# A change to a kernel

A Trainium2 kernel in raw Bass for eight cores. Each change is traced through the code before it is run; then its result is given, and at the end why.

## The inputs

From the reference program:

~~~python
kernel_name = 'mk_flamingo_gated_d2_seqx_r8_7cd373'
~~~

The reference program's inputs, by name, type and shape, before any split over the cores:

~~~text
x: float32 [4, 256, 256]
ctx_512: float32 [4, 256, 64]
g_xattn: float32 [2]
g_ffn: float32 [2]
L0_xattn_q_norm_w: float32 [256]
L0_xattn_k_norm_w: float32 [64]
L0_xattn_w_out: float32 [256, 256]
L0_ffn_w1: float32 [1024, 256]
L0_ffn_b1: float32 [1024]
L0_ffn_w2: float32 [256, 1024]
L0_ffn_b2: float32 [256]
L1_xattn_Wq: float32 [2048, 256]
L1_xattn_w_kc_q: float32 [16, 128, 192]
L1_xattn_w_kc_kv: float32 [16, 128, 64]
L1_xattn_W_qr: float32 [16, 192, 64]
L1_xattn_W_kr: float32 [16, 64, 64]
L1_xattn_Wo: float32 [256, 2048]
L1_ffn_router_w: float32 [64, 256]
L1_ffn_gate_up_proj: float32 [64, 128, 256]
L1_ffn_down_proj: float32 [64, 256, 64]
L1_ffn_shared_gate_w: float32 [64, 256]
L1_ffn_shared_up_w: float32 [64, 256]
L1_ffn_shared_down_w: float32 [256, 64]
L1_ffn_shared_expert_gate_w: float32 [1, 256]
~~~

## The kernel

This version passes the check below. Parts that the changes do not touch are left out, as marked.

~~~python
from contextlib import ExitStack
import numpy as np
import concourse.bass as bass
from concourse import mybir
ALU = mybir.AluOpType
ACT = mybir.ActivationFunctionType
AX = mybir.AxisListType
F32 = mybir.dt.float32
F32R = mybir.dt.float32r
BF16 = mybir.dt.bfloat16
P = 128
CORES = 8
SEQS, T, D = 4, 256, 256
HALVES = T // P
DC = 64
KD = D // P
KT = T // P
EPS = 1e-5
TINY = 1e-5
NEG = -1e30
ROUND = 12582912.0
QH, HD, GROUPS = 16, 16, 4
SETS = QH // GROUPS
STRIP = 2 * HD
HID = 1024
HK = HID // P
HALF = HID // 2
LH, LK, LQ, LR = 16, 128, 192, 64
HP = LH // 2
FCH = 2 * LQ // P
LHALF = LQ // 2
LREST = LHALF - DC
KEYW = 2 * P
FOLDW = (("wqr", KEYW), ("wkr", P), ("wkckv", 2 * DC), ("wo", 2 * D))
QUERYW = (("wq", 2 * D), ("wkcq", 2 * LQ))
E, EI, TOPK = 64, 64, 8
QUAD = 4
QUADS = E // QUAD
QI = QUAD * EI
GW = KD * 2 * QI
QW = GW + 2 * D
RAW_QUADS, OWN_QUADS, FOLD_QUADS = 2, 4, 6
HI_SLOTS = 9
AHEAD = 5
CHUNK = GW // 4
RW = E + 1
SHARED = (("router", KD * RW), ("gate_up", KD * 2 * EI), ("down", D))
PARAMS = (("b1", HID), ("b2", D))
KEYS_IN = (("ctx", KT * DC), ("kw", DC))
ROPE = (("cos0", HD), ("sin0", HD), ("cos0k", KT * HD), ("sin0k", KT * HD))
QUERIES_IN = (("g", 4), ("qw", D), *ROPE)
CONSTS = (("ident", P), ("causal", T), ("cosk", KT * DC), ("sink", KT * DC), ("cosq", FCH * P), ("sinq", FCH * P))
CONSTS_EARLY = P + T
def offsets(table):
    at, out = 0, {}
    for name, w in table:
        out[name] = (at, w)
        at += w
    return out, at
def pair_order(a):
    lo, hi = (a[:, n * LHALF:(n + 1) * LHALF] for n in range(2))
    own = [np.concatenate([lo[j, :DC], hi[j, :DC]]) for j in range(2)]
    return np.stack([*own, np.concatenate([lo[0, DC:], lo[1, DC:], hi[0, DC:], hi[1, DC:]])])
def shape_constants(half):
    f32 = np.float32
    tabs, width = offsets(CONSTS)
    ropes, rope_width = offsets(ROPE)
    c, rope = np.zeros((P, width), f32), np.zeros((P, rope_width), f32)
    def put(name, a):
        (at, w), into = (tabs[name], c) if name in tabs else (ropes[name], rope)
        into[:, at:at + w] = np.asarray(a, f32).reshape(P, w)
    t = np.arange(T, dtype=f32)
    mine = slice(half * P, (half + 1) * P)
    def angles(dim):
        inv = (f32(1.0) / f32(10000.0) ** (np.arange(0, dim, 2, dtype=f32) / f32(dim))).astype(f32)
        return (t[:, None] * inv[None, :]).astype(f32)
    def by_tile(a):
        return a.reshape(KT, P, -1).transpose(1, 0, 2)
    def signed(s):
        h = s.shape[-1] // 2
        return np.concatenate([-s[:, :h], s[:, h:]], -1)
    put("ident", np.eye(P))
    put("causal", np.where(t[None, :] <= t[mine, None], 0.0, NEG))
    a0 = np.concatenate([angles(HD)] * 2, -1)
    scale = f32(HD ** -0.5)
    put("cos0", np.cos(a0)[mine] * scale)
    put("sin0", signed(np.sin(a0))[mine] * scale)
    put("cos0k", by_tile(np.cos(a0)))
    put("sin0k", by_tile(signed(np.sin(a0))))
    ak = np.repeat(angles(DC), 2, -1)
    put("cosk", by_tile(np.cos(ak)))
    put("sink", by_tile(signed(np.sin(ak))))
    aq = np.repeat(angles(LQ), 2, -1)[mine]
    cos, sin = np.cos(aq), np.sin(aq)
    cross = np.concatenate([sin[:, LHALF:], -sin[:, :LHALF]], -1)
    for name, a in (("cosq", cos), ("sinq", cross)):
        put(name, pair_order(np.stack([a.T, a.T])).transpose(1, 0, 2))
    return c, rope
LAG = {"heads": 0, "split": 1, "queries": 1, "reduced": 2, "scores": 3, "sums": 3, "scaled": 4, "turned": 5, "values": 6, "output": 7}
PE_ORDER = ("heads", "turned", "scores", "queries", "folds", "output", "values", "reduced")
ACT_ORDER = ("heads", "folds", "split", "scores", "values", "reduced")
POOL_ORDER = ("scaled", "queries")
DVE_ORDER = ("turned", "scores", "queries", "sums")
PE_LAST = (("turned", 4), ("scores", 6), ("reduced", 7), ("values", 3), ("scores", 7), ("output", 2), ("turned", 5),
           ("values", 4), ("output", 3), ("turned", 6), ("values", 5), ("output", 4), ("turned", 7), ("values", 6),
           ("output", 5), ("values", 7), ("output", 6), ("output", 7))
ACT_LAST = (("split", 8), ("reduced", 7), ("scores", 6), ("values", 3), ("scores", 7), ("split", 9), ("values", 4),
            ("values", 5), ("values", 6), ("values", 7))
POOL_LAST = (("scaled", 5), ("low", 7), ("scaled", 6), ("scaled", 7), ("low", 8), ("low", 9))
DVE_LAST = (("turned", 4), ("scores", 6), ("scores", 7), ("sums", 6), ("turned", 5), ("sums", 7), ("turned", 6), ("turned", 7))
LAST = HP + 1
SPLIT_AT = {q - 1: q for q in range(AHEAD, QUADS)}
FOLD_KINDS = ("keys", "output")
FOLDS = HP * len(FOLD_KINDS)
FOLDED = {"scores": 2, "attn": 3, "norm": 6, "aT": 7, "h1": 11, "y": 13, "step 2": 15, "step 3": 16}
POINTS = list(FOLDED)
FOLD_BANK = (7, 6, 7, 3, 4, 5, 7, 6, 3, 7, 2, 0, 3, 0, 1, 4)
FOLD_BY_DVE = (0, 12)
TURNED_BANK = (4, 5, 0, 1)
WARM = {"start": 18, "scores": 1, "attn": 0, "norm": 0, "gelu": 3, "y": 0, "router": 3}
def folds_before(point):
    n = POINTS.index(point)
    return FOLDED[POINTS[n - 1]] if n else 0
def folds_by(dve, end):
    return sum((n in FOLD_BY_DVE) == dve for n in range(end))
def last_fold_in(bank, end=FOLDS):
    return max((n for n in range(end) if FOLD_BANK[n] == bank), default=None)
def heads_bank(p):
    return 3 if p == 1 else 7
def query_bank(p):
    return 5 if p in (1, 3) else 2
def reduced_bank(p):
    return 2 if p == HP - 1 else 6
def scores_pair(p):
    return 3 if p == HP - 1 else 0
def values_bank(p):
    return 2 if p == HP - 1 else 5
def last_user(bank_of, p):
    return max((n for n in range(p) if bank_of(n) == bank_of(p)), default=None)
def at_step(i, stage):
    p = i - LAG[stage]
    return (p,) if 0 <= p < HP else ()
def in_order(stages, i):
    return [(stage, p) for stage in stages for p in at_step(i, stage)]
class OwnSteps:
    def __init__(self, eng, sem):
        self.eng, self.sem, self.n = eng, sem, 0
    def __call__(self, ins):
        self.n += 1
        ins.then_inc(self.sem, 1)
        self.eng.wait_ge(self.sem, self.n)
def flamingo_core(nc, x, keys_in, queries_in, consts, params, wout, w1, w2, fold_w, query_w, shared, experts, out):
    tabs, CONSTW = offsets(CONSTS)
    pars, PARW = offsets(PARAMS)
    kins, KINW = offsets(KEYS_IN)
    qins, QINW = offsets(QUERIES_IN)
    fws, FW = offsets(FOLDW)
    qws, QRW = offsets(QUERYW)
    shas, SHW = offsets(SHARED)
    with ExitStack() as stack:
        def sb(name, shape, dt=F32):
            return stack.enter_context(nc.sbuf_tensor(name, shape, dt))
        def sem(name):
            return stack.enter_context(nc.semaphore(name))
        pair_bank = [stack.enter_context(nc.psum_tensor(f"pair_bank{i}", [P, 2, 512], F32)) for i in range(4)]
        bank = [pair_bank[i // 2][:, i % 2, :] for i in range(8)]
        with ExitStack() as room:
            def rsb(name, shape, dt=F32):
                return room.enter_context(nc.sbuf_tensor(name, shape, dt))
            w_raw, ternary = rsb("w_raw", [P, 2, KD * HID]), rsb("ternary", [P, 2 * KD * HID], BF16)
            fold_raw, query_raw = rsb("fold_raw", [P, FOLD_QUADS * QW]), rsb("query_raw", [P, HP * QRW])
            own_quads = rsb("own_quads", [P, OWN_QUADS * QW])
            qk_room, mout = rsb("qk_room", [P, 3 * GW]), rsb("mout", [P, HP, D])
            qk = qk_room[:, 0:HP * KEYW].rearrange("p (h c) -> p h c", h=HP)
        w_low, w_high = sb("w_low", [P, RAW_QUADS * QW], F32R), sb("w_high", [P, 3 * KD * HID - RAW_QUADS * QW], F32R)
        fold_low, query_low = sb("fold_low", [P, FOLD_QUADS * QW], F32R), sb("query_low", [P, HP * QRW], F32R)
        own_low = sb("own_low", [P, OWN_QUADS * QW], F32R)
        qk_high, mout_high = sb("qk_high", [P, 3 * GW], F32R), sb("mout_high", [P, HP * D], F32R)
        x_sb, kin, qin = sb("x_sb", [P, D]), sb("kin", [P, KINW]), sb("qin", [P, QINW])
        ctx_sb = kin[:, 0:KT * DC].rearrange("p (i d) -> p i d", d=DC)
        c_sb, par = sb("c_sb", [P, CONSTW]), sb("par", [P, PARW])
        tg = sb("tg", [P, 4])
        stats, mv = sb("stats", [P, 6]), sb("mv", [P, 2])
        var_eps, rstd, minus_rstd, x_sum, sq_sum = (sb(n, [P, 1]) for n in ("var_eps", "rstd", "minus_rstd", "x_sum", "sq_sum"))
        minus_half, squares = sb("minus_half", [P, 1]), sb("squares", [P, D])
        xn = sb("xn", [P, D])
        filler = sb("filler", [P, 2 * T], BF16)
        ones = sb("ones", [P, P])
        table_warm = sb("table_warm", [P, 8])
        def const(name):
            at, w = tabs[name]
            return c_sb[:, at:at + w]
        def param(name):
            for table, room in ((pars, par), (kins, kin), (qins, qin)):
                if name in table:
                    at, w = table[name]
                    return room[:, at:at + w]
        ident = const("ident")
        probs_all = sb("probs_all", [P, 4, 2 * T])
        probs = [probs_all[:, s].rearrange("p (j t) -> p j t", j=2) for s in range(4)]
        probsT_all = sb("probsT_all", [P, 4, 2, KT, P])
        probsT = [probsT_all[:, s] for s in range(4)]
        set_probs = [probs_all[:, 2 * n:2 * n + 2].rearrange("p s (j t) -> p (s j) t", t=T) for n in range(2)]
        set_probsT = [probsT_all[:, 2 * n:2 * n + 2].rearrange("p s j k t -> p (s j) k t") for n in range(2)]
        negmax = sb("negmax", [P, QH])
        w1q = ternary[:, 0:KD * HID].rearrange("p (k n) -> p k n", k=KD)
        w2q = ternary[:, KD * HID:].rearrange("p (k n) -> p k n", k=HK)
        w_abs = sb("w_abs", [P, 4])
        w_mean, w_scale = sb("w_mean", [P, 2]), sb("w_scale", [P, 2])
        unround, rounding = sb("unround", [P, 1]), sb("rounding", [P, 1])
        spread = sb("spread", [P, P])
        w2_gain, b2_gain = sb("w2_gain", [P, 1]), sb("b2_gain", [P, D])
        kvtmp = sb("kvtmp", [P, KT, DC])
        kv_r = sb("kv_r", [P, KT, 2 * DC])
        keys_c = sb("keys_c", [P, T])
        sh_sb = sb("sh_sb", [P, SHW])
        def lat(p, name):
            room, table, width = (fold_raw, fws, FW) if name in fws else (query_raw, qws, QRW)
            at, w = table[name]
            return room[:, p * width + at:p * width + at + w]
        quad_rooms = ((own_quads[:], own_low[:], OWN_QUADS), (w_raw[:].rearrange("p n w -> p (n w)"), w_low[:], RAW_QUADS),
                      (fold_raw[:], fold_low[:], FOLD_QUADS), (query_raw[:], query_low[:], QUADS))
        def quad_place(q, part):
            for *room, count in quad_rooms:
                if q < count:
                    return room[part][:, q * QW:(q + 1) * QW]
                q -= count
        def quad(q):
            return quad_place(q, 0)
        def quad_lo(q):
            return quad_place(q, 1)
        def spare_columns(n):
            return mout[:, n:n + 2].rearrange("p h c -> p (h c)")
        def sha(name):
            at, w = shas[name]
            return sh_sb[:, at:at + w]
        with ExitStack() as room:
            def rsb(name, shape, dt=F32):
                return room.enter_context(nc.sbuf_tensor(name, shape, dt))
            ksq, kn, kr, ktmp = (rsb(n, [P, KT, DC]) for n in ("ksq", "kn", "kr", "ktmp"))
            rkr, rk = rsb("rkr", [P, 1 + KT]), rsb("rk", [P, 1 + KT])
            qrot, qtmp = rsb("qrot", [P, QH, HD]), rsb("qtmp", [P, QH, HD])
# ... lines 243 to 278 left out
        def quad_hi(q):
            return hi_slots[q % HI_SLOTS]
        def split_chunks(q):
            return 4 * min(q + 1, AHEAD)
        def split_low(eng, q, lo, hi):
            return eng.tensor_tensor(quad_lo(q)[:, lo:hi], quad(q)[:, lo:hi], quad_hi(q).bitcast(F32)[:, lo:hi],
                                     ALU.subtract)
        def across(a, n):
            return a.unsqueeze(1).broadcast_to([P, n, a.shape[-1]])
# ... lines 288 to 334 left out
            def fold_weights(p):
                sp.dma_start(fold_raw[:, p * FW:(p + 1) * FW], fold_w[p]).then_inc(fold_in[p], 16)
# ... lines 337 to 379 left out
            for lo, other in ((0, hw), (hw, 0)):
                last = nc.gpsimd.tensor_tensor(grouped(ktmp)[:, :, :, lo:lo + hw], grouped(kn)[:, :, :, other:other + hw],
                                               by_group(s0k[:, :, lo:lo + hw]), ALU.mult)
            own(last)
            own(nc.gpsimd.tensor_tensor(kr[:], kr[:], ktmp[:], ALU.add))
            g.wait_ge(strips_zero, 1)
            g.wait_ge(k_root, 1)
            for i in range(KT):
                nc.gpsimd.tensor_scalar(k_strips[:, i, :, 0:HD], grouped(kr)[:, i], rk[:, 1 + i:2 + i], 0.0, ALU.mult, ALU.add
                                        ).then_inc(kr_ready, 1)
            own(nc.gpsimd.memset(v_strips[:], 0.0))
            own(nc.gpsimd.memset(one_strips[:], 0.0))
            for n in range(2):
                nc.gpsimd.tensor_copy(v_strips[:, :, n, :, n * HD:(n + 1) * HD], ctx_sb.rearrange("p i (g d) -> p i g d", d=HD)
                                      ).then_inc(v_ready, 1)
                nc.gpsimd.memset(one_strips[:, n, n * HD:(n + 1) * HD], 1.0).then_inc(v_ready, 1)
            nc.gpsimd.memset(unround[:], -ROUND).then_inc(unround_ready, 1)
            nc.gpsimd.memset(rounding[:], ROUND).then_inc(unround_ready, 1)
            def half_absolutes(dst, raw, spare):
                own(nc.gpsimd.tensor_scalar(dst, raw, 0.0, -NEG, ALU.max, ALU.min))
                own(nc.gpsimd.tensor_scalar(spare, raw, 0.5, 1.0, ALU.mult, ALU.mult))
                own(nc.gpsimd.tensor_tensor(dst, dst, spare, ALU.subtract))
            def fold_half(columns):
                w = columns.shape[-1] // 2
                return nc.gpsimd.tensor_tensor(columns[:, 0:w], columns[:, 0:w], columns[:, w:], ALU.add)
            def inverse_deviation(sum_ready, root_ready):
                g.wait_ge(sum_ready, 1)
                own(nc.gpsimd.tensor_scalar(var_eps[:], sq_sum[:], 1.0 / D, D * D * EPS, ALU.mult, ALU.add))
                last = nc.gpsimd.tensor_tensor(rstd[:], var_eps[:], minus_half[:], ALU.pow)
                last.then_inc(root_ready, 1)
            q = HID // 2
            g.wait_ge(w1_in, 16)
            half_absolutes(spare_columns(4), w_raw[:, 0, 2 * q:3 * q], spare_columns(6))
            half_absolutes(spare_columns(6), w_raw[:, 0, 3 * q:4 * q], spare_columns(2))
            own(nc.gpsimd.tensor_tensor(spare_columns(4), spare_columns(4), spare_columns(6), ALU.add))
            fold_half(spare_columns(4)).then_inc(w_folded, 1)
            g.wait_ge(w2_in, 16)
            half_absolutes(spare_columns(6), w_raw[:, 1, 3 * q:4 * q], spare_columns(2))
            fold_half(spare_columns(6)).then_inc(w_folded, 1)
            g.wait_ge(w_scale_ready, 1)
            for n in range(KD):
                cols = w_raw[:, 0, n * HID:(n + 1) * HID]
                nc.gpsimd.tensor_scalar(cols, cols, w_scale[:, 0:1], ROUND, ALU.mult, ALU.add).then_inc(w_rounded, 1)
            inverse_deviation(b_var, b_root)
            g.wait_ge(par_in, 16)
            g.wait_ge(tg_ready, 1)
            own(nc.gpsimd.tensor_tensor(b2_gain[:], param("b2"), tg[:, 2:3].broadcast_to([P, D]), ALU.mult))
            g.wait_ge(w_scale_ready, 2)
            nc.gpsimd.tensor_scalar(w_raw[:, 1], w_raw[:, 1], w_scale[:, 1:2], ROUND, ALU.mult, ALU.add).then_inc(w_rounded, 1)
            g.wait_ge(x1_done, 1)
            nc.gpsimd.tensor_tensor(x_biased[:], x_sb[:], b2_gain[:], ALU.add).then_inc(x_biased_ready, 1)
            g.wait_ge(c2_in, 16)
            half = DC // 2
            cosk = const("cosk").rearrange("p (i d) -> p i d", d=DC)
            sink = const("sink").rearrange("p (i d) -> p i d", d=DC)
            for lo, other in ((0, half), (half, 0)):
                nc.gpsimd.tensor_tensor(kvtmp[:, :, lo:lo + half], ctx_sb[:, :, other:other + half],
                                        sink[:, :, lo:lo + half], ALU.mult)
            own(nc.gpsimd.tensor_tensor(kv_r[:, :, 0:DC], ctx_sb, cosk, ALU.mult))
            own(nc.gpsimd.tensor_tensor(kv_r[:, :, 0:DC], kv_r[:, :, 0:DC], kvtmp[:], ALU.add))
            nc.gpsimd.tensor_copy(kv_r[:, :, DC:2 * DC], kv_r[:, :, 0:DC]).then_inc(kv_ready, 1)
            g.wait_ge(c_var, 1)
            own(nc.gpsimd.tensor_scalar(var_eps[:], sq_sum[:], 1.0 / D, D * D * EPS, ALU.mult, ALU.add))
            own(nc.gpsimd.tensor_tensor(rstd[:], var_eps[:], minus_half[:], ALU.pow))
            nc.gpsimd.tensor_scalar(spread[:], ident, rstd[:], 0.0, ALU.mult, ALU.add).then_inc(spread_ready, 1)
            def low_of_half(n):
                g.wait_ge(e_hi_ready, n + 1)
                for c in range(2 * (n % 2), 2 * (n % 2) + 2):
                    split_low(nc.gpsimd, n // 2, c * CHUNK, (c + 1) * CHUNK).then_inc(e_lo_pool, 1)
            def add_turned(p):
                if p < HP - 1:
                    g.wait_ge(lq_turned, p + 1)
                    nc.gpsimd.tensor_tensor(own_cos[p % 2][:], own_cos[p % 2][:], partner_sin[p % 2][:], ALU.add
                                            ).then_inc(roped, 1)
            def scale_probs(p):
                g.wait_ge(linv_ready, p + 1)
                for j in range(2):
                    h = 2 * p + j
                    last = nc.gpsimd.tensor_scalar(probs[p % 4][:, j], probs[p % 4][:, j], linv[:, h:h + 1], 0.0,
                                                   ALU.mult, ALU.add)
                last.then_inc(lscaled, 1)
            stages_pool = {"queries": add_turned, "scaled": scale_probs, "low": low_of_half}
            for i in range(LAST):
                for stage, p in in_order(POOL_ORDER, i):
                    stages_pool[stage](p)
                if i >= 2:
                    low_of_half(i - 2)
            for stage, p in POOL_LAST:
                stages_pool[stage](p)
            inverse_deviation(d_var, d_root)
            g.wait_ge(d_root, 1)
            nc.gpsimd.tensor_scalar(minus_rstd[:], rstd[:], -1.0, 0.0, ALU.mult, ALU.add).then_inc(d_root, 1)
        def root(act, var_ready, root_ready):
            act.wait_ge(var_ready, 1)
            nc.scalar.activation(rstd[:], var_eps[:], ACT.Sqrt).then_inc(root_ready, 1)
        warmed = []
        def warm(func):
            n = len(warmed)
            warmed.append(func)
            nc.scalar.activation(table_warm[:, n:n + 1], ones[:, 0:1], func)
        def evacuated(s):
            return s // 2 + 1
        def nums_place(c):
            return bank[6 if c == 0 else 3][:, 0:P]
        def sums_place(c):
            return bank[6 if c == 0 else 0][:, P:2 * P]
        def fold_home(n):
            p, kind = n // len(FOLD_KINDS), FOLD_KINDS[n % len(FOLD_KINDS)]
            home = {"keys": qk, "output": mout}[kind][:, p]
            return home, bank[FOLD_BANK[n]][:, 0:home.shape[-1]]
        def folds_at(point, dve):
            return [n for n in range(folds_before(point), FOLDED[point]) if (n in FOLD_BY_DVE) == dve]
        @block.scalar
        def _(act):
            own = OwnSteps(act, act_own)
            act.dma_start(kin[:], keys_in).then_inc(kin_in, 16)
            act.dma_start(c_sb[:, 0:P], consts[:, 0:P]).then_inc(ident_in, 16)
            act.wait_ge(ones_ready, 2)
            warm(ACT.Sqrt)
            act.wait_ge(a_var, 1)
            nc.scalar.activation(rk[:, 0:1], rkr[:, 0:1], ACT.Sqrt).then_inc(a_root, 1)
            act.wait_ge(k_var, 1)
            nc.scalar.activation(rk[:, 1:], rkr[:, 1:], ACT.Sqrt).then_inc(k_root, 1)
            act.wait_ge(qin_in, 16)
            nc.scalar.activation(tg[:], param("g"), ACT.Tanh).then_inc(tg_ready, 1)
            def copy_folds(point):
                for n in folds_at(point, False):
                    act.wait_ge(folded, n + 1)
                    home, src = fold_home(n)
                    nc.scalar.copy(home, src).then_inc(fold_act, 1)
            act.wait_ge(kT_ready, 1)
            nc.scalar.copy(keysT[:], bank[4][:, 0:T]).then_inc(keysT_sb, 1)
            act.wait_ge(qT_ready, 2)
            nc.scalar.copy(qT[:, 2:4].rearrange("p s t -> p (s t)"), bank[6][:, 0:2 * P]).then_inc(qT_sb_act, 1)
            def exps(s):
                if s >= 2:
                    act.wait_ge(pT_ready, 2 * (s - 1))
                for g in range(GROUPS):
                    at = GROUPS * s + g
                    act.wait_ge(negmax_ready, at + 1)
                    nc.scalar.activation(set_probs[s % 2][:, g], masked[s % 2][:, g], ACT.Exp, bias=negmax[:, at:at + 1],
                                         scale=-1.0).then_inc(exp_done, 1)
            def evacuate_pT(s):
                act.wait_ge(pT_ready, 2 * s + 2)
                if s >= 2:
                    act.wait_ge(pv_done, s - 1)
                nc.scalar.copy(set_probsT[s % 2][:, 2:4].rearrange("p g k t -> p (g k t)"), bank[5]).then_inc(pT_sb_act, 1)
            def absolutes(n):
                act.wait_ge(w1_in, 16)
                cols = (HID, 3 * HID // 2)[n]
                spare = qk[:, 2:].rearrange("p h c -> p (h c)")[:, 0:cols]
                if n > 0:
                    act.wait_ge(w2_in, 16)
                    act.wait_ge(w_abs_act, n)
                nc.scalar.activation(spare, w_raw[:, n, 0:cols], ACT.Abs, accum_out=w_abs[:, 2 * n:2 * n + 1]
                                     ).then_inc(w_abs_act, 1)
            for s in range(SETS + 1):
                if s < SETS:
                    exps(s)
                if s == 0:
                    copy_folds("scores")
                if s == SETS:
                    absolutes(0)
                if s >= 1:
                    evacuate_pT(s - 1)
            absolutes(1)
            copy_folds("attn")
            def signs(n, rounded, lo, hi):
                act.wait_ge(w_rounded, rounded)
                return nc.scalar.activation(ternary[:, n * KD * HID + lo:n * KD * HID + hi], w_raw[:, n, lo:hi], ACT.Sign,
                                            bias=unround[:])
            warm(ACT.Gelu)
            def squared(ready, done):
                act.wait_ge(ready, 1)
                nc.scalar.activation(squares[:], xn[:], ACT.Square, accum_out=sq_sum[:]).then_inc(done, 1)
            act.wait_ge(unround_ready, 2)
            signs(0, 1, 0, HID).then_inc(wq_ready, 1)
            squared(xb_ready, b_var)
            signs(0, 2, HID, KD * HID).then_inc(wq_ready, 1)
            act.wait_ge(w_abs_act, 2)
            copy_folds("norm")
            copy_folds("aT")
            for n in range(2):
                act.wait_ge(pre_ready, n + 1)
                nc.scalar.activation(hid[:, n], pre[:, n], ACT.Gelu).then_inc(gelu_done, 1)
            signs(1, KD + 1, 0, KD * HID).then_inc(wq_ready, 1)
            copy_folds("h1")
            for n in range(2):
                act.wait_ge(hT_turned, 2 * n + 2)
                nc.scalar.activation(hqT[:, n, D:2 * D], bank[TURNED_BANK[2 * n + 1]][:, 0:D], ACT.Copy, bias=-ROUND
                                     ).then_inc(hqT_act, 1)
            act.wait_ge(kvT_ready, 1)
            nc.scalar.copy(keys_c[:], bank[1][:, 0:T]).then_inc(keys_c_sb, 1)
            squared(xc_ready, c_var)
            act.wait_ge(hT_ready, 2)
            nc.scalar.copy(hT[:, 1], bank[5][:, 0:P]).then_inc(hT_act, 1)
            copy_folds("y")
            warm(ACT.Exp)
            def exps_c(p):
                act.wait_ge(lneg_ready, p + 1)
                if p >= 4:
                    act.wait_ge(lpT_ready, p - 3)
                for j in range(2):
                    h = 2 * p + j
                    last = nc.scalar.activation(probs[p % 4][:, j], pair_bank[scores_pair(p)][:, j, 0:T], ACT.Exp, bias=lneg[:, h:h + 1],
                                                accum_out=lsum[:, h:h + 1])
                last.then_inc(lexp_done, 1)
            def evacuate_heads(p):
                act.wait_ge(heads_ready, p + 1)
                if p >= 2:
                    act.wait_ge(lq_ready, p - 1)
                nc.scalar.copy(q_heads[p % 2][:].rearrange("p j t -> p (j t)"), bank[heads_bank(p)][:, 0:2 * P]).then_inc(heads_sb, 1)
            def evacuate_q(p):
                act.wait_ge(qr_ready, p + 1)
                if p >= 2:
                    act.wait_ge(ls_ready, p - 1)
                nc.scalar.copy(q_pair[p % 2][:], bank[reduced_bank(p)][:, 0:P]).then_inc(q_pair_sb, 1)
            def evacuate_ctx(p):
                act.wait_ge(lpv_done, p + 1)
                if p >= 2:
                    act.wait_ge(lout_done, p - 1)
                nc.scalar.copy(ctxT[p % 2][:], bank[values_bank(p)][:, 0:P]).then_inc(ctxT_sb, 1)
            def split_high(q, half):
                act.wait_ge(e_in[q], 16)
                if 5 <= q < 7:
                    act.wait_ge(qr_ready, HP)
                if 7 <= q < HI_SLOTS:
                    act.wait_ge(lout_done, HP)
                if q >= HI_SLOTS:
                    act.wait_ge(gate_ready, q - HI_SLOTS + 2)
                cols = slice(half * GW // 2, (half + 1) * GW // 2)
                nc.scalar.copy(quad_hi(q)[:, cols], quad(q)[:, cols]).then_inc(e_hi_ready, 1)
            stages_act = {"heads": evacuate_heads, "scores": exps_c, "values": evacuate_ctx, "reduced": evacuate_q}
            stages_act["split"] = lambda n: split_high(*divmod(n, 2))
            for i in range(LAST):
                for stage in ACT_ORDER:
                    if stage == "folds":
                        if f"step {i}" in FOLDED:
                            copy_folds(f"step {i}")
                    else:
                        for p in at_step(i, stage):
                            stages_act[stage](p)
            for stage, p in ACT_LAST:
                stages_act[stage](p)
            act.wait_ge(xd_ready, 1)
            nc.scalar.activation(squares[:], xn[:], ACT.Square, accum_out=sq_sum[:]).then_inc(d_var, 1)
            act.wait_ge(hTd_ready, 2)
            nc.scalar.copy(hT[:, 1], bank[4][:, 0:P]).then_inc(hTd_act, 1)
            act.wait_ge(hTd_dve, 1)
            act.wait_ge(hTd_act, 1)
            nc.scalar.copy(hT_hi[:].rearrange("p k t -> p (k t)"), hT[:].rearrange("p k t -> p (k t)")).then_inc(hT_hi_ready, 1)
            act.wait_ge(rmax_ready, 1)
            nc.scalar.activation(rexp[:], bank[6][:, 0:E], ACT.Exp, bias=rmax[:, 0:1], scale=rstd[:]).then_inc(rexp_done, 1)
            act.wait_ge(d_root, 2)
            nc.scalar.activation(sgate[:], bank[6][:, E:RW], ACT.Exp, scale=minus_rstd[:]).then_inc(sgate_done, 1)
            warm(ACT.Silu)
            def gates(n):
                act.wait_ge(gate_ready, n + 1)
                if n >= 2:
                    act.wait_ge(act_ready, n - 1)
                w = EI if n == 0 else QI
                nc.scalar.activation(silu[n % 2][:, 0:w], bank[n % 4][:, 0:w], ACT.Silu, scale=rstd[:]).then_inc(silu_done, 1)
            def evacuate_act(n):
                act.wait_ge(actT_ready, n + 1)
                src = bank[4 + n % 2]
                if n == 0:
                    nc.scalar.copy(actT_shared[:], src[0:EI, 0:P]).then_inc(actT_sb, 1)
                else:
                    if n >= 3:
                        act.wait_ge(down_done, n - 1)
                    nc.scalar.copy(actT[n % 2][:].rearrange("p c t -> p (c t)"), src[:, 0:2 * P]).then_inc(actT_sb, 1)
            for n in range(QUADS + 1):
                if n == 2:
                    gates(n)
                if n >= 2:
                    evacuate_act(n - 2)
                if n in SPLIT_AT:
                    split_high(SPLIT_AT[n], 0)
                if n != 2:
                    gates(n)
                if n in SPLIT_AT:
                    split_high(SPLIT_AT[n], 1)
            for n in range(QUADS - 1, QUADS + 1):
                evacuate_act(n)
        @block.tensor
        def _(pe):
            def fold_keys(p, dst):
                for f in range(KEYW // P):
                    last = nc.tensor.matmul(dst[:, f * P:(f + 1) * P], lat(p, "wqr")[:, f * P:(f + 1) * P],
                                            lat(p, "wkr"), start=True, stop=True)
                return last
            def fold_output(p, dst):
                wkckv = lat(p, "wkckv").rearrange("p (j d) -> p j d", j=2)
                wo = lat(p, "wo").rearrange("p (j d) -> p j d", j=2)
                for j in range(2):
                    last = nc.tensor.matmul(dst[j * DC:(j + 1) * DC], wkckv[:, j], wo[:, j], start=True, stop=True)
                return last
            def copied_out(b, end=FOLDS):
                n = last_fold_in(b, end)
                if n is not None:
                    copy_done(n)
            def copy_done(n):
                by_dve = n in FOLD_BY_DVE
                pe.wait_ge(fold_dve if by_dve else fold_act, folds_by(by_dve, n + 1))
            def folds(point):
                for n in range(folds_before(point), FOLDED[point]):
                    p, kind = n // len(FOLD_KINDS), FOLD_KINDS[n % len(FOLD_KINDS)]
                    pe.wait_ge(fold_in[p], 16)
                    if FOLD_BANK[n] == 3:
                        pe.wait_ge(oT_sb, KD)
                    if FOLD_BANK[n] == 6 and point == "scores":
                        pe.wait_ge(qT_sb_act, 1)
                    elif FOLD_BANK[n] == 6:
                        pe.wait_ge(aT_sb, 1)
                    if FOLD_BANK[n] in (4, 5) and point == "norm":
                        pe.wait_ge(pT_sb_dve, SETS)
                        pe.wait_ge(pT_sb_act, SETS)
                    elif FOLD_BANK[n] == 4:
                        pe.wait_ge(tables_ready, 1)
                    if FOLD_BANK[n] == 0:
                        pe.wait_ge(hqT_dve, 2)
                    if FOLD_BANK[n] == 1:
                        pe.wait_ge(keys_c_sb, 1)
                    if FOLD_BANK[n] == 2:
                        pe.wait_ge(w_scale_ready, 2)
                    copied_out(FOLD_BANK[n], n)
                    {"keys": fold_keys, "output": fold_output}[kind](p, fold_home(n)[1]).then_inc(folded, 1)
            def keep_clock(count, free_bank):
                for _ in range(count):
                    nc.tensor.matmul(free_bank, filler[:, 0:P], filler[:], start=True, stop=True)
# ... lines 710 to 717 left out
            for s in range(SETS):
                last = nc.tensor.transpose(bank[5 + s // 2][:, s % 2 * P:(s % 2 + 1) * P],
                                           q_strips[:, s].rearrange("p g d -> p (g d)"), ident)
                if s % 2 == 1:
                    last.then_inc(qT_ready, 1)
            strip = lambda g: slice(g * STRIP, (g + 1) * STRIP)
            def scores(s):
                if s == 0:
                    pe.wait_ge(keysT_sb, 1)
                    pe.wait_ge(qT_sb_dve, 1)
                else:
                    pe.wait_ge(negmax_ready, GROUPS * s)
                if s == 2:
                    pe.wait_ge(qT_sb_act, 1)
                for g in range(GROUPS):
                    last = nc.tensor.matmul(bank[g][:, 0:T], qT[strip(g), s], keysT[strip(g)], start=True, stop=True)
                last.then_inc(scores_ready, 1)
            def turn_probs(s, half):
                if s >= 1:
                    pe.wait_ge((pT_sb_dve, pT_sb_act)[half], s)
                dst = bank[4 + half].rearrange("p (j k t) -> p j k t", j=2, k=KT)
                for j in range(2):
                    g = 2 * half + j
                    pe.wait_ge(exp_done, GROUPS * s + g + 1)
                    for k in range(KT):
                        last = nc.tensor.transpose(dst[:, j, k], set_probs[s % 2][:, g, k * P:(k + 1) * P], ident)
                last.then_inc(pT_ready, 1)
# ... lines 745 to 763 left out
            def values(s):
                for part in range(2):
                    sums_or_values(s, part)
# ... lines 767 to 770 left out
            def weight_sum(n):
                pe.wait_ge(ones_ready, 2)
                pe.wait_ge(w_abs_act, n + 1)
                pe.wait_ge(w_abs_dve, n + 1)
                if n == 0:
                    pe.wait_ge(negmax_ready, QH)
                else:
                    pe.wait_ge(w_scale_ready, 1)
                for i, at in enumerate((2 * n, 2 * n + 1, 2 * n + 1)):
                    last = nc.tensor.matmul(bank[2][:, n:n + 1], ones[:], w_abs[:, at:at + 1], start=(i == 0), stop=(i == 2))
                last.then_inc(w_sum_ready, 1)
# ... lines 782 to 813 left out
            for k in range(KD):
                pe.wait_ge(wq_ready, k + 1)
                for n in range(2):
                    last = nc.tensor.matmul(bank[n], aT[:, k], w1q[:, k, n * HALF:(n + 1) * HALF],
                                            start=(k == 0), stop=(k == KD - 1))
                    if k == KD - 1:
                        last.then_inc(h1_ready, 1)
            folds("h1")
            pe.wait_ge(pre_ready, 2)
            keep_clock(WARM["gelu"], bank[0])
            for bank_next in (4, 5):
                copied_out(bank_next, FOLDED["h1"])
            pe.wait_ge(pre_ready, 2)
            for quarter in range(4):
                n, at = divmod(quarter, 2)
                pe.wait_ge(h_rnd_ready, n + 1)
                for c in range(2):
                    cols = slice((2 * at + c) * P, (2 * at + c + 1) * P)
                    last = nc.tensor.transpose(bank[TURNED_BANK[quarter]][:, c * P:(c + 1) * P], h_rnd[:, n, cols], ident)
                last.then_inc(hT_turned, 1)
            pe.wait_ge(wq_ready, KD + 1)
            copied_out(2, FOLDED["h1"])
            for c in range(HK):
                if c % 2 == 0:
# ... lines 838 to 851 left out
            def spread_deviations():
                pe.wait_ge(spread_ready, 1)
                nc.tensor.matmul(bank[4][:, 0:P], ones[:], spread[:], start=True, stop=True).then_inc(deviations, 1)
            def heads(p):
# ... lines 856 to 860 left out
                else:
                    if p == 1:
                        copied_out(3, FOLDED["y"])
                    before = last_user(heads_bank, p)
                    if before is not None:
                        pe.wait_ge(heads_sb, before + 1)
                wq = lat(p, "wq").rearrange("p (k j l) -> p k j l", k=KD, j=2)
# ... lines 868 to 872 left out
            def queries(p):
                pe.wait_ge(heads_sb, p + 1)
                before = last_user(query_bank, p)
                if before is not None:
                    pe.wait_ge(lq_turned, before + 1)
                elif p == 1:
# ... lines 879 to 884 left out
                for c in range(4):
                    rows = slice(c * LREST, (c + 1) * LREST)
                    last = nc.tensor.matmul(dst[rows, 2 * P:3 * P], w[:, 2 * P + c * LREST:2 * P + (c + 1) * LREST], q[:, c % 2],
                                            start=True, stop=True)
                last.then_inc(lq_ready, 1)
            def reduced(p):
# ... lines 891 to 900 left out
                for j in range(2):
                    nc.tensor.matmul(dst[j * DC:(j + 1) * DC, 0:P], qk[:, p, j * DC:(j + 1) * DC], own_cos[p % 2][:, j],
                                     start=True, stop=False, skip_group_check=True)
                nc.tensor.matmul(dst[:, 0:P], qk[:, p, P:2 * P], own_cos[p % 2][:, 2], start=False, stop=True,
                                 skip_group_check=True).then_inc(qr_ready, 1)
            def scores_c(p):
# ... lines 907 to 915 left out
                for j in range(2):
                    rows = slice(j * DC, (j + 1) * DC)
                    last = nc.tensor.matmul(pair_bank[scores_pair(p)][:, j, 0:T], q_pair[p % 2][rows], keys_c[rows], start=True, stop=True)
                last.then_inc(ls_ready, 1)
            def turn_probs_c(p):
                pe.wait_ge(lscaled, p + 1)
                if p >= 1:
                    pe.wait_ge(lpT_sb, p)
                else:
                    copied_out(4)
                dst = bank[4].rearrange("p (j k t) -> p j k t", j=2, k=KT)
                for j in range(2):
                    for k in range(KT):
                        last = nc.tensor.transpose(dst[:, j, k], probs[p % 4][:, j, k * P:(k + 1) * P], ident)
                last.then_inc(lpT_ready, 1)
# ... lines 931 to 943 left out
            def output(p):
                pe.wait_ge(ctxT_sb, p + 1)
                copy_done(len(FOLD_KINDS) * p + 1)
                if p == 0:
                    copied_out(3)
                nc.tensor.matmul(bank[3][:, 0:D], ctxT[p % 2][:], mout[:, p], start=(p == 0), stop=(p == HP - 1)
                                 ).then_inc(lout_done, 1)
# ... lines 951 to 999 left out
            def turn_act(n):
                pe.wait_ge(act_ready, n + 1)
                dst = bank[4 + n % 2]
                if n == 0:
                    last = nc.tensor.transpose(dst[0:EI, 0:P], act_w[0][:, 0:EI], ident)
                else:
                    if n >= 2:
                        pe.wait_ge(actT_sb, n - 1)
                    for c in range(2):
                        last = nc.tensor.transpose(dst[:, c * P:(c + 1) * P], act_w[n % 2][:, c * P:(c + 1) * P], ident)
                last.then_inc(actT_ready, 1)
            def down(n):
                acc = bank[7][:, 0:D]
                pe.wait_ge(actT_sb, n + 1)
                if n == 0:
                    nc.tensor.matmul(acc, actT_shared[:], sha("down")[0:EI], start=True, stop=False).then_inc(down_done, 1)
                    return
                for c in range(2):
                    at = GW + c * D
                    last = nc.tensor.matmul(acc, actT[n % 2][:, c], quad(n - 1)[:, at:at + D], start=False,
                                            stop=(n == QUADS and c == 1))
                last.then_inc(down_done, 1)
# ... lines 1022 to 1033 left out
        def statistics(own, var_ready):
            own(nc.vector.bn_stats(stats[:], x_sb[:]))
            own(nc.vector.bn_aggr(mv[:], stats[:]))
            nc.vector.tensor_scalar(var_eps[:], mv[:, 1:2], EPS, None, ALU.add).then_inc(var_ready, 1)
        def normalised(own, dve, root_ready, done):
            dve.wait_ge(root_ready, 1)
            own(nc.vector.reciprocal(rstd[:], rstd[:]))
            nc.vector.tensor_scalar(xn[:], x_sb[:], mv[:, 0:1], rstd[:], ALU.subtract, ALU.mult).then_inc(done, 1)
        @block.vector
        def _(dve):
# ... lines 1044 to 1071 left out
            def maxima(s):
                dve.wait_ge(scores_ready, s + 1)
                if s == 0:
                    dve.wait_ge(causal_in, 16)
                if s >= 2:
                    dve.wait_ge(exp_done, GROUPS * (s - 1))
                for g in range(GROUPS):
                    at = GROUPS * s + g
                    nc.vector.tensor_tensor_reduce(masked[s % 2][:, g], bank[g][:, 0:T], const("causal"), -1.0, -NEG,
                                                   ALU.add, ALU.min, accum_out=negmax[:, at:at + 1]).then_inc(negmax_ready, 1)
            def evacuate_pT(s):
                dve.wait_ge(pT_ready, 2 * s + 1)
                if s >= 2:
                    dve.wait_ge(pv_done, s - 1)
                nc.vector.tensor_copy(set_probsT[s % 2][:, 0:2].rearrange("p g k t -> p (g k t)"), bank[4]).then_inc(pT_sb_dve, 1)
            def normalise_sets(c):
                if c == 0:
                    dve.wait_ge(pv_done, 2)
                dve.wait_ge(sums_ready, c + 1)
                own(nc.vector.reciprocal(psum_inv[:], sums_place(c)))
                dve.wait_ge(pv_done, 2 * c + 2)
                nc.vector.tensor_tensor(oT[:, c], nums_place(c), psum_inv[:], ALU.mult).then_inc(oT_sb, 1)
            def copy_folds(point):
                for n in folds_at(point, True):
                    dve.wait_ge(folded, n + 1)
                    home, src = fold_home(n)
                    nc.vector.tensor_copy(home, src).then_inc(fold_dve, 1)
            def sum_absolutes(n):
                dve.wait_ge(w_folded, n + 1)
                nc.vector.tensor_reduce(w_abs[:, 2 * n + 1:2 * n + 2], spare_columns((4, 6)[n])[:, 0:D], AX.X, ALU.add
                                        ).then_inc(w_abs_dve, 1)
            def weight_scale(n):
                dve.wait_ge(w_sum_ready, n + 1)
                own(nc.vector.tensor_scalar(w_mean[:, n:n + 1], bank[2][:, n:n + 1], 1.0 / (D * HID), TINY, ALU.mult, ALU.max))
                nc.vector.reciprocal(w_scale[:, n:n + 1], w_mean[:, n:n + 1]).then_inc(w_scale_ready, 1)
            maxima(0)
            copy_folds("scores")
            for s in range(SETS):
                if s + 1 < SETS:
# ... lines 1111 to 1121 left out
            def centred(done):
                nc.vector.scalar_tensor_tensor(out=xn[:], in0=x_sb[:], scalar=float(D), in1=x_sum[:].broadcast_to([P, D]),
                                               op0=ALU.mult, op1=ALU.subtract).then_inc(done, 1)
# ... lines 1125 to 1133 left out
            dve.wait_ge(aT_ready, 1)
            nc.vector.tensor_scalar(aT[:].rearrange("p k t -> p (k t)"), bank[6][:, 0:D], -ROUND, None, ALU.add
                                    ).then_inc(aT_sb, 1)
            weight_scale(1)
# ... lines 1138 to 1147 left out
            own(nc.vector.tensor_reduce(hmax2[:, 0:1], hid[:, 0], AX.X, ALU.max, apply_absolute_value=True))
            own(nc.vector.tensor_scalar(hmax2[:, 0:1], hmax2[:, 0:1], TINY, None, ALU.max))
            dve.wait_ge(gelu_done, 2)
            own(nc.vector.tensor_reduce(hmax2[:, 1:2], hid[:, 1], AX.X, ALU.max, apply_absolute_value=True))
# ... lines 1152 to 1155 left out
            for n in range(2):
                dve.wait_ge(hT_turned, 2 * n + 1)
                nc.vector.tensor_scalar(hqT[:, n, 0:D], bank[TURNED_BANK[2 * n]][:, 0:D], -ROUND, None, ALU.add).then_inc(hqT_dve, 1)
            own(nc.vector.tensor_scalar(w2_gain[:], w_mean[:, 1:2], tg[:, 2:3], None, ALU.mult))
            own(nc.vector.tensor_scalar(hdeq[:], hstep[:], w2_gain[:], None, ALU.mult))
            dve.wait_ge(y_ready, 1)
            dve.wait_ge(x_biased_ready, 1)
# ... lines 1163 to 1166 left out
            nc.vector.tensor_copy(hT[:, 0], bank[4][:, 0:P]).then_inc(hT_dve, 1)
            copy_folds("y")
            cosq = const("cosq").rearrange("p (f t) -> p f t", f=FCH)
            sinq = const("sinq").rearrange("p (f t) -> p f t", f=FCH)
# ... lines 1171 to 1177 left out
            def turn(p):
# ... lines 1179 to 1184 left out
                nc.vector.tensor_tensor(mine[:], src, cosq, ALU.mult)
                low, high = slice(0, P // 2), slice(P // 2, P)
                nc.vector.tensor_tensor(partner[high], src[low], sinq[low], ALU.mult)
                nc.vector.tensor_tensor(partner[low], src[high], sinq[high], ALU.mult).then_inc(lq_turned, 1)
# ... lines 1189 to 1191 left out
            def maxima_c(p):
                dve.wait_ge(ls_ready, p + 1)
                nc.vector.tensor_reduce(lneg[:, 2 * p:2 * p + 2], pair_bank[scores_pair(p)][:, :, 0:T],
                                        AX.X, ALU.max, negate=True).then_inc(lneg_ready, 1)
            def invert_sums(p):
                dve.wait_ge(lexp_done, p + 1)
                heads_of = slice(2 * p, 2 * p + 2)
                nc.vector.reciprocal(linv[:, heads_of], lsum[:, heads_of]).then_inc(linv_ready, 1)
            def evacuate_lpT(p):
                dve.wait_ge(lpT_ready, p + 1)
                if p >= 4:
                    dve.wait_ge(lpv_done, p - 3)
                nc.vector.tensor_copy(probsT[p % 4].rearrange("p j k t -> p (j k t)"), bank[4]).then_inc(lpT_sb, 1)
# ... lines 1205 to 1221 left out
            dve.wait_ge(d_root, 1)
            nc.vector.tensor_scalar(rmax[:], rmax[:], rstd[:], None, ALU.mult).then_inc(rmax_ready, 1)
            dve.wait_ge(rexp_done, 1)
            own(nc.vector.max(top8[:], rexp[:]))
# ... lines 1226 to 1228 left out
            nc.vector.reciprocal(tinv[:], tsum[:])
            own(nc.vector.tensor_scalar(sgate[:], sgate[:], 1.0, None, ALU.add))
            nc.vector.reciprocal(sgate[:], sgate[:])
            own(nc.vector.scalar_tensor_tensor(out=comb[:], in0=chosen[:], scalar=0.0, in1=rexp[:],
                                               op0=ALU.is_lt, op1=ALU.mult))
            nc.vector.tensor_scalar(sgate[:], sgate[:], rstd[:], None, ALU.mult)
            own(nc.vector.tensor_scalar(comb[:], comb[:], tinv[:], rstd[:], ALU.mult, ALU.mult))
            def weigh(n):
# ... lines 1237 to 1256 left out
def laid_out(f):
    c = np.ascontiguousarray
    def rows(*vs):
        return c(np.broadcast_to(np.concatenate([v.reshape(-1) for v in vs])[None], (P, sum(v.size for v in vs))))
    def kmajor(w):
        return w.T.reshape(-1, P, w.shape[0]).transpose(1, 0, 2)
    def pairs_by_row(w, rows_axis):
        w = w.reshape((HP, 2) + w.shape[1:])
        return w.transpose(0, 2, 1, 3).reshape(HP, w.shape[2], -1)
# ... lines 1266 to 1304 left out
ARGS = ("x", "keys_in", "queries_in", "consts", "params", "wout", "w1", "w2", "fold_w", "query_w", "shared", "experts")
def kernel(**inputs):
    import concourse.bacc as bacc
    from concourse.bass_utils import run_bass_kernel_spmd
    nc = bacc.Bacc("TRN2", target_bir_lowering=False, num_devices=CORES)
    per_core = laid_out({k: np.asarray(v) for k, v in inputs.items()})
    args = [nc.dram_tensor(k, per_core[0][k].shape, mybir.dt.from_np(per_core[0][k].dtype), kind="ExternalInput").ap()
            for k in ARGS]
    out = nc.dram_tensor("y", (P, D), F32, kind="ExternalOutput").ap()
    flamingo_core(nc, *args, out)
    r = run_bass_kernel_spmd(nc, per_core, core_ids=list(range(CORES)))
    return np.stack([r.results[core]["y"] for core in range(CORES)]).reshape(SEQS, T, D)
~~~

## The check

Each version is built for the chip and then run in the instruction-level simulator with its race detector on. The run must end, and the outputs must be finite and agree with the reference within bounds. A version can fail by a data race, a semaphore race, a deadlock, NaN or inf, wrong values, a read of memory that it has not written, or a refusal by the build. The simulator fills memory that was never written with NaN and refuses most reads of bytes that still belong to an earlier tile.

## Change 1, to the kernel above

~~~diff
--- before.py
+++ after.py
@@ -114,7 +114,7 @@
 FOLDS = HP * len(FOLD_KINDS)
 FOLDED = {"scores": 2, "attn": 3, "norm": 6, "aT": 7, "h1": 11, "y": 13, "step 2": 15, "step 3": 16}
 POINTS = list(FOLDED)
-FOLD_BANK = (7, 6, 7, 3, 4, 5, 7, 6, 3, 7, 2, 0, 3, 0, 1, 4)
+FOLD_BANK = (7, 6, 7, 3, 4, 5, 7, 2, 6, 3, 7, 0, 3, 0, 1, 4)
 FOLD_BY_DVE = (0, 12)
 TURNED_BANK = (4, 5, 0, 1)
 WARM = {"start": 18, "scores": 1, "attn": 0, "norm": 0, "gelu": 3, "y": 0, "router": 3}
@@ -502,8 +502,8 @@
             nc.scalar.activation(rk[:, 1:], rkr[:, 1:], ACT.Sqrt).then_inc(k_root, 1)
             act.wait_ge(qin_in, 16)
             nc.scalar.activation(tg[:], param("g"), ACT.Tanh).then_inc(tg_ready, 1)
-            def copy_folds(point):
-                for n in folds_at(point, False):
+            def copy_folds(point, which=slice(None)):
+                for n in folds_at(point, False)[which]:
                     act.wait_ge(folded, n + 1)
                     home, src = fold_home(n)
                     nc.scalar.copy(home, src).then_inc(fold_act, 1)
@@ -563,7 +563,7 @@
                 act.wait_ge(pre_ready, n + 1)
                 nc.scalar.activation(hid[:, n], pre[:, n], ACT.Gelu).then_inc(gelu_done, 1)
             signs(1, KD + 1, 0, KD * HID).then_inc(wq_ready, 1)
-            copy_folds("h1")
+            copy_folds("h1", slice(0, 1))
             for n in range(2):
                 act.wait_ge(hT_turned, 2 * n + 2)
                 nc.scalar.activation(hqT[:, n, D:2 * D], bank[TURNED_BANK[2 * n + 1]][:, 0:D], ACT.Copy, bias=-ROUND
~~~

### Trace

1. Hunks in order.
   - Hunk 1 changes `FOLD_BANK`. Folds 7, 8, 9, 10 move from banks 6, 3, 7, 2 to banks 2, 6, 3, 7. Entries 0-6 and 11-15 are unchanged and the length stays 16.
   - Hunk 2 gives the scalar-queue `copy_folds` a parameter `which`, default `slice(None)`, applied to `folds_at(point, False)`. It touches `folded`, `fold_act`, `qk` and `mout`.
   - Hunk 3 calls `copy_folds("h1", slice(0, 1))` on the scalar queue.

2. Placement of fold 7. Is bank 2 free? "h1" covers folds 7 to 10, since `FOLDED["aT"]` is 7 and `FOLDED["h1"]` is 11. For bank 2, PE executes `pe.wait_ge(w_scale_ready, 2)`. That increment comes from the reciprocal in `weight_scale(1)`, which follows an `own` wait on the DVE read of `bank[2]`. `copied_out(2, 7)` finds no earlier bank-2 fold. The DVE reads of bank 2 precede the write, so this closes.

3. Folds 8, 9, 10.
   - Fold 8, bank 6: `pe.wait_ge(aT_sb, 1)` covers the DVE read of `bank[6][:, 0:D]`. `copied_out(6, 8)` finds fold 1, needing `fold_act` >= 1.
   - Fold 9, bank 3: `pe.wait_ge(oT_sb, KD)`, then `copied_out(3, 9)` finds fold 3, count 3.
   - Fold 10, bank 7: `copied_out(7, 10)` finds fold 6, count 6.
   - Scalar copies for "scores" (fold 1), "attn" (2), "norm" (3, 4, 5) and "aT" (6) bring `fold_act` to 6 before the gelus. All three waits can be met.

4. Hunk 2's default. `[...][slice(None)]` returns the whole list, so the other points copy as before. The operands of `nc.scalar.copy(home, src)` remain PSUM to SBUF, in float32, legal for ScalarE.

5. Hunk 3 by hand. `folds_at("h1", False)` is [7, 8, 9, 10], because only 0 and 12 are in `FOLD_BY_DVE`. `[slice(0, 1)]` keeps [7]. The scalar queue waits `folded` >= 8, copies fold 7 to `mout[:, 3]`, and `fold_act` becomes 7. Who copies 8, 9 and 10? The scalar block is printed whole. Its later calls are `copy_folds("y")` and the `f"step {i}"` calls, whose ranges start at `folds_before`: 11 for "y", 13 for "step 2" and 15 for "step 3". The DVE version copies only folds 0 and 12. Nothing copies folds 8, 9, 10.

6. PE waits directly after "h1". `copied_out(4, 11)` finds fold 4, count 4; `copied_out(5, 11)` finds fold 5, count 5. `copied_out(2, FOLDED["h1"])` now finds fold 7, needing `folds_by(False, 8)` = 7. `fold_act` is 7, so the second-layer matmuls are released. The fold-7 copy does not wait on them, so there is no cycle here.

7. The "y" folds.
   - Fold 11, bank 0: waits `hqT_dve` >= 2; `copied_out(0, 11)` finds none. It raises `folded` to 12, and the scalar `copy_folds("y")` copies it, so `fold_act` = 8.
   - Fold 12, bank 3: `copied_out(3, 12)` finds fold 9, so `copy_done(9)` waits `fold_act` >= `folds_by(False, 10)` = 9. The value is at most 8. The next scalar fold copy is fold 13 at "step 2", and it waits `folded` >= 14, which needs fold 12 and fold 13 issued by PE in order.
   - DVE in `copy_folds("y")` waits `folded` >= 13, which also needs fold 12.
   
   PE and the scalar queue therefore hold each other, and DVE waits behind PE.

8. Does this depend on the unseen site of the PE's "y" call? Overall, `fold_act` can receive only 14 - 3 = 11 increments. `output(7)` calls `copy_done(15)`, which needs 14. `output(4)` calls `copy_done(9)`, needing 9, and `output(5)` calls `copy_done(11)`, needing 10. The final wait for 14 can never pass wherever that call stands.

9. Could a race or a NaN be met before the stop? Missing copies remove readers of banks 6, 3 and 7; they add none. `qk[:, 4]`, `mout[:, 4]` and `qk[:, 5]` would be unfilled by their folds, but their readers come in `reduced` and `output`, after the PE "y" folds if the scalar and DVE order is mirrored. The PE bodies of `heads`, `reduced`, `scores_c`, `values_c` and some of the lines around the second layer are left out. Printed lines show no earlier unordered pair. `fold_act` is incremented from the scalar queue alone, so no semaphore race appears either.

10. Weighing. The bank permutation itself closes through `copied_out`. The certain fault is the slice that drops three copies: PE should stop at fold 12 waiting for `fold_act` 9 while it holds at 8, and DVE waits for `folded` 13. The forecast is a deadlock on every schedule.

Verdict before the run: it deadlocks (chance of passing: 2 in 100).

### Result

The version deadlocked.

~~~text
DeadlockException: Deadlock detected!
simulate(): machine quiescent with 38 timeline(s) still parked — deadlock:
  core 0 I-1773: parked on SemWait { wait: SyncWait { sync_type: semaphore, id: 205, ant_name: Some("hT_ready"), wait_mode: sem_ge_imm, wait_value: Some(1), wait_reg: None }, receive_overhead_ns: 7 }
  core 0 I-194: parked on SemWait { wait: SyncWait { sync_type: semaphore, id: 214, ant_name: Some("lq_turned"), wait_mode: sem_ge_imm, wait_value: Some(1), wait_reg: None }, receive_overhead_ns: 35 }
[cut]
~~~

## Trying a fix

Step 5 found it: nothing copies folds 8, 9, 10, so `copy_done(9)` wants 9 of `fold_act`. The printed `hT_ready` 1 is likely DVE's wait behind stopped PE; `lq_turned` 1 is Pool's `add_turned(0)`. The rest of "h1" needs copying after the `hqT` loop.

~~~diff
--- before.py
+++ after.py
@@ -569,4 +569,5 @@
                 nc.scalar.activation(hqT[:, n, D:2 * D], bank[TURNED_BANK[2 * n + 1]][:, 0:D], ACT.Copy, bias=-ROUND
                                      ).then_inc(hqT_act, 1)
+            copy_folds("h1", slice(1, None))
             act.wait_ge(kvT_ready, 1)
             nc.scalar.copy(keys_c[:], bank[1][:, 0:T]).then_inc(keys_c_sb, 1)
~~~

The two slices cover folds 7 to 10 once each in ascending order, so `fold_act` reaches 10 before "y" and 14 in all. The `hqT` loop needs only `hT_turned`, whose printed PE waits ask for folds 4 and 5. Fold 7 alone releases bank 2. The remaining risk is a left-out PE wait for fold 8, 9 or 10 before `hT_turned`, or a hidden reader of the moved banks; both seem unlikely. Chance of passing: 92 in 100.

The patched version passed the check.

The patched version passed in the simulator and was not run on a chip. The added call cures the fault: folds 7 to 10 are each copied once, and the early release of bank 2 is kept. It adds no wait that the unsliced call lacked and gives up no part of the change. The try's reading of `hT_ready` and its doubt about other PE waits rested on left-out lines. Dropping the slice would also mend it, but would undo the split.

## Why change 1 failed

The rule comes from the code: `copy_done(n)` turns a fold's index into a count with `folds_by`, so every earlier copy on the same queue has to be made, once and in order. Before the change, the unsliced call made all four "h1" copies before ScalarE went on. A chip would hang too (not run): the wait is unsatisfiable, a hang cause the Trainium skill lists in "Debugging Trainium Hangs".

The trace in hindsight. The forecast was right. Step 5 decided it.

Step 7 is false in "so `fold_act` = 8": the run stopped with `hT_ready` below 1 and ScalarE waits for 2 before `copy_folds("y")`, so the count is 7. Its claim that DVE waits for `folded` >= 13 likely fails as well, since DVE likely stopped earlier, at its own wait on `hT_ready`. Step 10 repeats both ("holds at 8", "DVE waits for `folded` 13").

Step 8 is false in "`output(5)` calls `copy_done(11)`, needing 10": `folds_by(False, 12)` is 11.

PE's "y" call is left out, so the stop at fold 12 stays likely. The pass of the patched version bears out steps 2 and 3, that the bank permutation closes.

To carry over. When a change slices a list of copies whose completions are counted, list every index and check that each is still copied exactly once, in the order that the counts assume. Then compare the reachable total with every later wait, following each queue's own order to see how far it gets.
